# A change to a kernel

A Trainium2 kernel in raw Bass. Each change is traced through the code before it is run; then its result is given, and at the end why.

## The inputs

The reference program's inputs, by name, type and shape:

~~~text
x: float32 [8, 128, 256]
fside_S2_0: float32 [128]
ctx_2048: float32 [8, 128, 256]
mask_SxS2_bc0: bool [128, 128]
mask_BxS2_bk0: bool [8, 128]
L0_attn_Wq: float32 [256, 256]
L0_attn_Wk: float32 [256, 256]
L0_attn_Wv: float32 [256, 256]
L0_attn_Wo: float32 [256, 256]
L0_attn_bo: float32 [256]
L0_xattn_k: float32 [16, 256]
L0_ffn_shared_w1: float32 [2, 256, 176]
L0_ffn_shared_b1: float32 [2, 176]
L0_ffn_shared_w2: float32 [2, 176, 256]
L0_ffn_shared_b2: float32 [2, 256]
L0_ffn_routed_w1: float32 [16, 256, 176]
L0_ffn_routed_b1: float32 [16, 176]
L0_ffn_routed_w2: float32 [16, 176, 256]
L0_ffn_routed_b2: float32 [16, 256]
L0_ffn_centroids: float32 [16, 256]
L0_ffn_bias: float32 [16]
L1_attn_Wq: float32 [256, 256]
L1_attn_bq: float32 [256]
L1_attn_Wk: float32 [256, 256]
L1_attn_bk: float32 [256]
L1_attn_Wv: float32 [256, 256]
L1_attn_bv: float32 [256]
L1_attn_Wo: float32 [256, 256]
L1_attn_bo: float32 [256]
L1_xattn_Wq: float32 [256, 256]
L1_xattn_bq: float32 [256]
L1_xattn_Wk: float32 [64, 256]
L1_xattn_bk: float32 [64]
L1_xattn_Wv: float32 [64, 256]
L1_xattn_bv: float32 [64]
L1_xattn_Wo: float32 [256, 256]
L1_xattn_bo: float32 [256]
L1_ffn_router_w: float32 [32, 256]
L1_ffn_e_bias: float32 [32]
L1_ffn_W_gate: float32 [32, 256, 128]
L1_ffn_W_up: float32 [32, 256, 128]
L1_ffn_W_down: float32 [32, 128, 256]
L1_ffn_shared_gate: float32 [256, 256]
L1_ffn_shared_up: float32 [256, 256]
L1_ffn_shared_down: float32 [256, 256]
~~~

## The kernel

This version passes the check below. Parts that the changes do not touch are left out, as marked.

~~~python
from contextlib import ExitStack
import concourse.bass as bass
from concourse import mybir
from concourse.alu_op_type import AluOpType as ALU
ACT = mybir.ActivationFunctionType
AX = mybir.AxisListType
F32 = mybir.dt.float32
BF16 = mybir.dt.bfloat16
F16 = mybir.dt.float16
U8 = mybir.dt.uint8
U16 = mybir.dt.uint16
P = 128
B = 8
D = 256
DC = D // P
# ... lines 16 to 19 left out
HF = 512
NH = T // HF
CH, CI = 16, 8
NS, NR, FF, KR = 2, 16, 176, 4
# ... lines 24 to 27 left out
GROUP = 32
# ... lines 29 to 31 left out
SC = SLOTS // P
SCALE1 = 2.5
# ... lines 34 to 39 stand in the diff
        def sb(name, shape, dt=F32):
            return ctx.enter_context(nc.sbuf_tensor(name, shape, dt))
        sems = {}
        def S(name):
            if name not in sems:
                sems[name] = ctx.enter_context(nc.semaphore(name))
            return sems[name]
        X = sb("X", [P, B, D])
        xn = sb("xn", [P, B, D])
# ... lines 49 to 51 left out
        wr0 = sb("wr0", [P, 2048])
        WTs = [sb(f"WT{i}", [P, 4, DC, D]) for i in range(2)]
        ident = sb("ident", [P, P])
        identb = sb("identb", [P, P], BF16)
        identh = sb("identh", [P, P], F16)
        causal = sb("causal", [P, P], BF16)
        chgroup = sb("chgroup", [P, P])
        before = sb("before", [P, P], BF16)
        onesb = sb("onesb", [P, P], BF16)
        slot_iota = sb("slot_iota", [P, CAP])
        bbc = sb("bbc", [P, 5, D])
# ... lines 63 to 70 left out
        stats = sb("stats", [P, B, 6])
        mv = sb("mv", [P, B, 2])
# ... lines 73 to 80 stand in the diff
        W2 = R1[:, DC * F0:DC * F0 + NB0 * D].rearrange("p (k d) -> p k d", k=NB0)
# ... lines 82 to 103 stand in the diff
        ub = R2[:, 6144:8192].rearrange("p (b d) -> p b d", b=B)
        wb = R2[:, 12288:14336].rearrange("p (b d) -> p b d", b=B)
# ... lines 106 to 140 left out
        gp1 = wr0[:, 1704:1704 + B * 13].rearrange("p (b e) -> p b e", b=B)
        m81 = wr0[:, 1808:1872].rearrange("p (b e) -> p b e", b=B)
# ... lines 143 to 151 stand in the diff
        big1 = pb1[:, 0:128].rearrange("p (g a) -> p g a", a=2)
        small1 = pb1[:, 128:256].rearrange("p (g a) -> p g a", a=2)
        t1 = pb1[:, 256:320]
        t2 = pb1[:, 320:448].rearrange("p (g a) -> p g a", a=2)
# ... lines 156 to 168 left out
        EW16 = [two_experts(t_) for t_ in (
# ... lines 170 to 174 left out
            PT[:, :, :].rearrange("p a k -> p (a k)"))]
        PS = ctx.enter_context(nc.psum_tensor("PS", [P, 8, 512], F32))
# ... lines 177 to 194 stand in the diff
        def job_list(c):
            one = [(0, 0), (0, 1), (1, 0)] + ([] if c is CROSS else [(1, 1)])
# ... lines 197 to 206 stand in the diff
        GE = 4
        NGR = E1 // GE
# ... lines 209 to 211 left out
        def _(sp):
            tot = {}
            def load(dst, src, sem, **kw):
                tot[sem] = tot.get(sem, 0) + 16
                sp.dma_start(dst, src, **kw).then_inc(S(sem), 16)
# ... lines 217 to 223 left out
            def stack(c):
                scr = qk_scr[ATTENTIONS.index(c)]
                dv = c["dv"]
                tiles = 4 if c is CROSS else 2
                pitch = P // tiles
                for half in range(NH):
                    ts = slice(half * HF, (half + 1) * HF)
                    sp.wait_ge(S(f"att_parked{half}"), past(c, "parked") + 64)
                    for tile in range(tiles):
                        for w, parts in ((0, (0, 0, 1)), (1, (2, 3, 2))):
                            for term, part in enumerate(parts):
                                row = pitch * tile + dv * term
                                if w == 1 and c is CROSS:
                                    src = scr[part, 0:64, ts].rearrange("(g d) t -> d g t", g=8)
                                else:
                                    src = scr[part, :, ts].rearrange("(g s d) t -> s d g t", g=8, s=tiles)[tile]
# ... lines 240 to 251 stand in the diff
            sp.wait_ge(S("att_proj"), 2 * B)
            load(WTs[1][:, :, :, :], A["wt_s1"], "w_s1")
            for e in range(E1):
                if e == WRING:
                    stack(CROSS)
                if e >= WRING and e % GE == 0:
                    sp.wait_ge(S("cwA_lo"), (e - WRING) // GE + 1)
# ... lines 259 to 266 left out
        def _(pool):
            chain = [0]
            def link(ins):
                chain[0] += 1
                ins.then_inc(S("pool_chain"), 1)
                pool.wait_ge(S("pool_chain"), chain[0])
            g = nc.gpsimd
            link(g.memset(mhalf[:, :], -0.5))
# ... lines 275 to 282 stand in the diff
                        rstd_of(stage, b)
                    if b >= 1 and then:
# ... lines 285 to 292 left out
            g.affine_select(out=ident[:, :], in_=ident[:, :], compare_op=ALU.not_equal, fill=1.0, base=0,
                            pattern=[[-1, P]], channel_multiplier=1).then_inc(S("const"), 1)
            def add_row(c, stage, b):
# ... lines 296 to 326 stand in the diff
            g.tensor_copy(identh[:, :], ident[:, :]).then_inc(S("const"), 1)
            band(chgroup, chgroup[:, :].rearrange("p (a i) -> p a i", a=CH), 0, CI - 1,
                 [[-CI, CH], [0, CI]]).then_inc(S("const"), 1)
            link(g.memset(onesb[:, :], 1.0))
            g.affine_select(out=before[:, :], in_=onesb[:, :], compare_op=ALU.is_ge, fill=0.0, base=-1,
# ... lines 332 to 338 stand in the diff
                if h >= 2:
# ... lines 340 to 354 left out
            for half in range(NH):
                pool.wait_ge(S("xn16_hi"), half + 1)
                ts = slice(half * HF, (half + 1) * HF)
                pool.wait_ge(S("x_flat"), B)
                g.tensor_tensor(xn16[:, 1, :, ts], xnT[:, :, ts], xn16[:, 0, :, ts], ALU.subtract).then_inc(S("xn16_lo"), 1)
            for i in range(NH * NB0):
# ... lines 361 to 363 left out
                g.tensor_tensor(w1s[:, i % 4, 1, :, 0:m], W1[:, :, blk * P:blk * P + m], w1s[:, i % 4, 0, :, 0:m],
                                ALU.subtract).then_inc(S("w16_lo"), 1)
                g.tensor_tensor(w2s[0:m, i % 4, 1, :], W2[0:m, blk, :], w2s[0:m, i % 4, 0, :],
                                ALU.subtract).then_inc(S("w16_lo"), 1)
                if i == NB0 + 2:
# ... lines 369 to 376 stand in the diff
                pool.wait_ge(S("xs_hi"), b + 1)
                g.tensor_tensor(xs[1][:, b, :], xn[:, b, :], xs[0][:, b, :], ALU.subtract).then_inc(S("xs_lo"), 1)
            for j in range(NH * DC):
                half, ic = divmod(j, DC)
                pool.wait_ge(S("s_up"), j + 1)
                g.tensor_tensor(hs[:, ic, half * HF:(half + 1) * HF], gact[:, j % 2, :], uact[:, j % 2, :],
                                ALU.mult).then_inc(S("hs"), 1)
# ... lines 384 to 389 left out
        def _(act):
            s = nc.scalar
            chain = [0]
            def link(ins):
                chain[0] += 1
                ins.then_inc(S("act_chain"), 1)
                act.wait_ge(S("act_chain"), chain[0])
# ... lines 397 to 402 left out
            def park(c, half):
                scr = qk_scr[ATTENTIONS.index(c)]
                ts = slice(half * HF, (half + 1) * HF)
# ... lines 406 to 413 left out
            def attention(c, stage):
                n, H, dv, upb = c["n"], c["H"], c["dv"], c["upb"]
                cross = n == "ax"
                xnt(stage)
                act.wait_ge(S("small"), 16)
                for i, (half, w, cc) in enumerate(job_list(c)):
                    m = 64 if cross and w else P
                    act.wait_ge(S("att_qk_ps"), past(c, "qk_ps") + i + 1)
                    s.activation(pair[0:m, 2 * w, cc, half * HF:(half + 1) * HF], bank(i % 4, parts=m), ACT.Identity,
                                 bias=bcol[0:m, c["qb"], 2 * w + cc:2 * w + cc + 1]).then_inc(S("att_qk_hi"), 1)
# ... lines 424 to 455 stand in the diff
            act.dma_start(bbc[:, :, :], A["rows"]).then_inc(S("rows"), 16)
            attention(SELF0, 0)
            xnt(1)
            xnt(2)
            for half in range(NH):
                act.wait_ge(S("xnT_ready"), 2 * B + (half + 1) * B // NH)
                ts = slice(half * HF, (half + 1) * HF)
# ... lines 463 to 531 left out
            for k in range(SC):
                act.wait_ge(S("Y_ps"), k + 1)
                s.activation(Y2[:, 0, k, :], bank(4 + k % 4, D), ACT.Copy,
                             scale=wslot[:, k:k + 1]).then_inc(S("y_hi"), 1)
        @block.vector
        def _(dve):
            v = nc.vector
            chain = [0]
            def link(ins):
# ... lines 541 to 559 stand in the diff
                if stage < 5:
                    dve.wait_ge(S("x_updated"), stage * B + b + 1)
                    variance(b)
# ... lines 563 to 583 stand in the diff
                for i, (half, w, cc) in enumerate(job_list(c)):
                    m = 64 if cross and w else P
                    ts = slice(half * HF, (half + 1) * HF)
                    dve.wait_ge(S("att_qk_hi"), past(c, "qk_hi") + i + 1)
# ... lines 588 to 635 stand in the diff
            for b in range(B):
                v.scalar_tensor_tensor(ub[:, b, :], xn[:, b, :], skip[:, 0:1], CT[:, b, :], ALU.mult,
                                       ALU.mult).then_inc(S("ub"), 1)
            for b in range(B):
                dve.wait_ge(S("skip_ps"), b + 1)
                v.tensor_tensor(wb[:, b, :], CT[:, b, :], bank(4 + b % 2, 256), ALU.mult).then_inc(S("wb_ready"), 1)
            for h in range(CH):
                for m in range(DC):
# ... lines 644 to 647 left out
                    v.tensor_tensor(z, bank(i % 4).rearrange("p (b i j) -> p b i j", b=B, i=CI),
                                    x1.unsqueeze(3).broadcast_to([P, B, CI, CI]), ALU.mult).then_inc(S("z"), 1)
                    dve.wait_ge(S("z"), i + 1)
                    v.tensor_reduce(oT[:, m, :].rearrange("p (b c) -> p b c", b=B)[:, :, h * CI:(h + 1) * CI],
                                    z.rearrange("p b i j -> p b j i"), AX.X, ALU.add).then_inc(S("oT"), 1)
# ... lines 653 to 661 stand in the diff
            link(v.tensor_tensor(sc0[:, :, 0:NR], rs0, bias0[:, :].unsqueeze(1).broadcast_to([P, B, NR]), ALU.add))
# ... lines 663 to 678 left out
            for part in range(3):
                lo = part * GROUP + NS
# ... lines 681 to 685 left out
            for i in range(NH * NB0):
# ... lines 687 to 695 left out
                v.tensor_tensor(hg16[0:m, i % 3, 1, :], hg[0:m, i % 2, :], hg16[0:m, i % 3, 0, :],
                                ALU.subtract).then_inc(S("hg16"), 1)
                if i % NB0 == NB0 - 1:
                    half = i // NB0
                    dve.wait_ge(S("down0"), i + 1)
# ... lines 701 to 709 stand in the diff
            link(v.memset(mk1[:, :, E1:36], NEG))
# ... lines 711 to 811 left out
        def _(pe):
            PRODUCTS = ((0, 0), (0, 1), (1, 0))
            def mm(o_, l, r, start, stop):
                return nc.tensor.matmul(o_, l, r, start=start, stop=stop)
            def tr(o_, i_):
                k = i_.shape[0]
                return nc.tensor.transpose(o_, i_, ident[0:k, 0:k])
            def xnt(stage):
                for b in range(B):
# ... lines 821 to 824 left out
                    for cc in range(DC):
                        ins = tr(PS[:, TURN[stage] + b % 2, cc * P:(cc + 1) * P], xn[:, b, cc * P:(cc + 1) * P])
                    ins.then_inc(S("xnT_ps"), 1)
# ... lines 828 to 834 stand in the diff
                src = ctxT if cross else xnT
                pe.wait_ge(S("xnT_ready"), stage * B + B)
                for i, (half, w, cc) in enumerate(job_list(c)):
                    m = 64 if cross and w else P
                    if i >= 4:
                        pe.wait_ge(S("att_qk"), past(c, "qk") + i - 3)
                    for dc in range(DC):
                        ins = mm(bank(i % 4, parts=m), WT[:, w, dc, cc * P:cc * P + m],
                                 (src if w else xnT)[:, dc, half * HF:(half + 1) * HF], dc == 0, dc == 1)
# ... lines 844 to 932 stand in the diff
                    pe.wait_ge(S("wb_ready"), b - 1)
                mm(bank(4 + b % 2, 256), chgroup[:, :], ub[:, b, :], True, True).then_inc(S("skip_ps"), 1)
# ... lines 935 to 969 left out
            def up(i):
                half, blk = divmod(i, NB0)
                m = P if blk < NB0 - 1 else LAST0
                ts = slice(half * HF, (half + 1) * HF)
# ... lines 974 to 1014 left out
            WT = WTs[1]
            pe.wait_ge(S("w_s1"), 16)
            for j in range(NH * DC):
                half, ic = divmod(j, DC)
                ts = slice(half * HF, (half + 1) * HF)
                if j >= 2:
                    pe.wait_ge(S("s_up"), j - 1)
                for w in range(2):
                    for dc in range(DC):
# ... lines 1024 to 1030 stand in the diff
                    mm(o_, onesb[:, :], selb1[:, b2, :], b2 == 0, False)
                ins = mm(o_, before[:, :], selb1[:, b, :], b == 0, True)
# ... lines 1033 to 1050 left out
            def turn_onehots(k):
# ... lines 1052 to 1055 left out
                o_ = PS[:, 6 + k % 2, :].bitcast(F16)
# ... lines 1057 to 1104 left out
            for b in range(B):
                if b >= 4:
                    pe.wait_ge(S("x_updated"), 5 * B + b - 3)
                o_ = bank(b % 4, D)
# ... lines 1109 to 1116 left out
def lay_out(a):
    import numpy as np
    def wt(*ws):
# ... lines 1120 to 1140 left out
    rows = np.zeros((P, 5, D), np.float32)
# ... lines 1142 to 1152 left out
    gate, up = (a[f"L1_ffn_W_{n}"].reshape(E1, DC, P, I1).transpose(2, 0, 1, 3).reshape(P, E1, DC * I1)
                for n in ("gate", "up"))
# ... lines 1155 to 1165 stand in the diff
        small=small, rows=rows, toe=toe, sel=sel.reshape(3 * GROUP, F0),
        w1=w1.transpose(1, 0, 2).reshape(DC, P, F0).transpose(1, 0, 2),
# ... lines 1168 to 1185 left out
~~~

## The check

Each version is built for the chip and then run in the instruction-level simulator with its race detector on. The run must end, and the outputs must be finite and agree with the reference within bounds. A version can fail by a data race, a semaphore race, a deadlock, NaN or inf, wrong values, a read of memory that it has not written, or a refusal by the build. The simulator fills memory that was never written with NaN and refuses most reads of bytes that still belong to an earlier tile.

## Change 1, to the kernel above

~~~diff
--- before.py
+++ after.py
@@ -34,6 +34,7 @@
 ESPAN = [(0, 11), (11, 22), (22, 32)]
 WRING = 16
 NSMALL = 157 + NB0
+NMASK = B * P + P
 def decoder_kernel(nc, A, out):
     ctx = ExitStack()
     with ctx:
@@ -73,8 +74,10 @@
         rstd = sb("rstd", [P, B])
         veps = sb("veps", [P, B])
         mhalf = sb("mhalf", [P, 1])
-        mx = sb("mx", [P, 2, 8])
-        rec = sb("rec", [P, 2, 32])
+        mx = sb("mx", [P, 4, 8], BF16)
+        rec = sb("rec", [P, 2, 8])
+        nT = sb("nT", [P, 2, 2 * P])
+        negidb = sb("negidb", [P, P], BF16)
         b2cat = sb("b2cat", [NE0, D])
         R1 = sb("R1", [P, DC * F0 + NB0 * D])
         W1 = R1[:, 0:DC * F0].rearrange("p (c f) -> p c f", c=DC)
@@ -82,22 +85,20 @@
         EW = R1[:, 0:WRING * 3 * D].rearrange("p (e w) -> p e w", e=WRING)
         R2 = sb("R2", [P, 16384])
         pair = R2[:, 0:4096].bitcast(F16).rearrange("p (s c t) -> p s c t", s=4, c=DC)
-        Ph = R2[:, 0:2048].bitcast(F16).rearrange("p (n h k) -> p n h k", n=4, h=8)
-        Pl = R2[:, 2048:4096].bitcast(F16).rearrange("p (n h k) -> p n h k", n=4, h=8)
+        PTm = R2[:, 0:4096].rearrange("p (n h q) -> p n h q", n=4, h=8)
         QS = R2[:, 4096:8192].bitcast(F16).rearrange("p (g t) -> p g t", g=8)
         KSa = R1[:, 4096:8192].bitcast(F16).rearrange("p (g t) -> p g t", g=8)
         KSb = R2[:, 8192:12288].bitcast(F16).rearrange("p (g t) -> p g t", g=8)
-        VH = R2[:, 12288:13376].bitcast(F16)
-        VL = R2[:, 13376:14464].bitcast(F16)
-        V16 = [v_.rearrange("p (b h e) -> p b h e", b=B, h=16) for v_ in (VH, VL)]
-        V8 = [v_[:, 0:B * 72].rearrange("p (b h e) -> p b h e", b=B, h=8) for v_ in (VH, VL)]
+        VC = R2[:, 12288:12288 + B * 272].rearrange("p (b w) -> p b w", b=B)
         Toe = R2[:, 8192:12288].rearrange("p (h l) -> p h l", h=CH)
         xmask = R2[:, 14464:14464 + B * P // 2].bitcast(BF16).rearrange("p (b k) -> p b k", b=B)
         att = R2[:, 14976:14976 + 2 * D].rearrange("p (n d) -> p n d", n=2)
-        vf = att
         attT = R2[:, 15488:15488 + D].rearrange("p (c t) -> p c t", c=DC)
-        mk8 = R2[:, 15744:16000].bitcast(U8).rearrange("p (b k) -> p b k", b=B)
-        mq8 = R2[:, 16000:16032].bitcast(U8)
+        m8 = R2[:, 15744:15744 + NMASK // 4].bitcast(U8)
+        mk8 = m8[:, 0:B * P].rearrange("p (b k) -> p b k", b=B)
+        mq8 = m8[:, B * P:B * P + P]
+        LMs = R2[:, 12288:13312].bitcast(BF16).rearrange("p (n h k) -> p n h k", n=2, h=8)
+        LMx = wr0[:, 0:1024].bitcast(BF16).rearrange("p (n h k) -> p n h k", n=2, h=8)
         kv = R2[:, 0:2048].rearrange("p (n c t) -> p n c t", n=2, c=DC)
         zb = R2[:, 2048:4096].rearrange("p (n t) -> p n t", n=4)
         oT = R2[:, 4096:6144].rearrange("p (c t) -> p c t", c=DC)
@@ -143,9 +144,10 @@
         mg1 = wr0[:, 1872:1936].rearrange("p (b e) -> p b e", b=B)
         su1 = wr0[:, 1936:1944]
         rc1 = wr0[:, 1944:1952]
-        Pb = sb("Pb", [P, 2, 8, P])
-        PT = sb("PT", [P, 4, 4 * P])
-        PTh = PT[:, :, :].rearrange("p a k -> p (a k)").bitcast(F16).rearrange("p (n s k) -> p n s k", n=2, s=2)
+        VP = sb("VP", [P, 4096])
+        VS = VP[:, :].rearrange("p (b h e) -> p b h e", b=B, h=16)
+        Pb = VP[:, 0:2048].rearrange("p (a h k) -> p a h k", a=2, h=8)
+        PT = VP[:, 2048:4096].rearrange("p (a k) -> p a k", a=4)
         xs = [PT[:, 2 * n:2 * n + 2, :].rearrange("p a k -> p (a k)").bitcast(F16).rearrange("p (b d) -> p b d", b=B)
               for n in range(2)]
         pb1 = Pb[:, 1, :, :].rearrange("p h k -> p (h k)")
@@ -177,18 +179,18 @@
         def bank(i, n=512, parts=P):
             return PS[0:parts, i, 0:n]
         qk_scr = [nc.dram_tensor(f"qk_scr{i}", (4, D, T), F16, kind="Internal").ap() for i in range(3)]
-        SELF0 = dict(n="a0", H=16, dv=16, upb=2, wt=0, sc=0.25, qb=0, vb=None, ob=0, KS=KSa)
-        SELF1 = dict(n="a1", H=16, dv=16, upb=2, wt=1, sc=0.25, qb=1, vb=1, ob=2, KS=KSb)
-        CROSS = dict(n="ax", H=32, dv=8, upb=4, wt=0, sc=float(8.0 ** -0.5), qb=2, vb=3, ob=4, KS=KSb)
+        SELF0 = dict(n="a0", LM=LMs, H=16, dv=16, upb=2, wt=0, sc=0.25, qb=0, vb=None, ob=0, KS=KSa)
+        SELF1 = dict(n="a1", LM=LMs, H=16, dv=16, upb=2, wt=1, sc=0.25, qb=1, vb=1, ob=2, KS=KSb)
+        CROSS = dict(n="ax", LM=LMx, H=32, dv=8, upb=4, wt=0, sc=float(8.0 ** -0.5), qb=2, vb=3, ob=4, KS=KSb)
         ATTENTIONS = [SELF0, SELF1, CROSS]
         def past(c, event):
             total = 0
             for a in ATTENTIONS[:ATTENTIONS.index(c)]:
                 units = a["upb"] * B
-                total += {"qk_ps": jobs(a), "qk_hi": jobs(a), "qk": jobs(a), "ones": 1,
+                total += {"qk_ps": jobs(a), "qk_hi": jobs(a), "qk": jobs(a),
                           "stacked": 16 * 12 * (2 if a is CROSS else 1), "parked": 16 * 4,
-                          "s": units, "sub": units, "exph": units, "exp": units, "pl": units, "pv": units,
-                          "pt": units, "ptl": units, "pt_ps": 2 * units}.get(event, B)
+                          "s": units, "st": units, "pv": units, "nT": units, "t1": units, "att": units,
+                          "lm": units, "mx": 2 * units, "exp": 2 * units}.get(event, B)
             return total
         def jobs(c):
             return NH * (3 if c is CROSS else 4)
@@ -197,10 +199,12 @@
             return [(half, w, cc) for half in range(NH) for w, cc in one]
         def unit_heads(c, u):
             if c is CROSS:
-                rp, gh = divmod(u % 4, 2)
+                gh, rp = divmod(u % 4, 2)
                 return [(4 * (4 * gh + j) + 2 * rp + k, 32 * (2 * rp + k), 24, 4 * gh + j)
                         for k in range(2) for j in range(4)]
             return [(8 * (u % 2) + 2 * j + k, 64 * k, 48, 4 * (u % 2) + j) for k in range(2) for j in range(4)]
+        def mask_of(c, b):
+            return xmask[:, b, :] if c is CROSS else causal[:, :]
         def kv_head(c, h):
             return h // 4 if c["n"] == "ax" else h
         TURN = [0, 2, 4, 0, 0, 0]
@@ -240,12 +244,11 @@
                                 dst = (QS, c["KS"])[w]
                                 sp.dma_start(dst[row:row + dv, :, ts], src).then_inc(S(f"att_stacked{half}"), 16)
             stack(SELF0)
-            sp.wait_ge(S("att_s"), 2 * B)
+            sp.wait_ge(S("att_st"), 2 * B)
             load(W1[:, :, :], A["w1"], "w_e0")
             load(W2[:, :, :], A["w2"], "w_e0")
             load(b2cat[:, :], A["b2"], "b_e0")
-            load(mq8[:, :], A["mask_q"], "b_ax")
-            load(mk8[:, :, :], A["mask_k"], "b_ax")
+            load(m8[:, :], A["masks"], "b_ax")
             sp.wait_ge(S("att_proj"), B)
             load(WTs[0][:, :, :, :], A["wt_ax"], "w_ax")
             stack(SELF1)
@@ -275,8 +278,9 @@
             def rstd_of(stage, b):
                 pool.wait_ge(S("var_ready"), stage * B + b + 1)
                 link(g.tensor_scalar(veps[:, b:b + 1], mv[:, b, 1:2], EPS, None, ALU.add))
-                g.tensor_tensor(rstd[:, b:b + 1], veps[:, b:b + 1], mhalf[:, :],
-                                ALU.pow).then_inc(S("rstd_ready"), 1)
+                link(g.tensor_tensor(rstd[:, b:b + 1], veps[:, b:b + 1], mhalf[:, :], ALU.pow))
+                g.tensor_scalar(xn[:, b, :], X[:, b, :], mv[:, b, 0:1], rstd[:, b:b + 1], ALU.subtract,
+                                ALU.mult).then_inc(S("ln_done"), 1)
             def rstds(stage, then=None, first=0):
                 for b in range(B + 1):
                     if first <= b < B:
@@ -296,31 +300,33 @@
                 pool.wait_ge(S("rows"), 16)
                 pool.wait_ge(S("ln_done"), stage * B + b + 1)
                 g.tensor_tensor(X[:, b, :], X[:, b, :], bbc[:, c["ob"], :], ALU.add).then_inc(S("x_biased"), 1)
-            def low_parts(c, next_stage, then=None):
-                cross = c is CROSS
-                V, nkv, dv = (V8, 8, 8) if cross else (V16, 16, 16)
-                for b in range(B):
-                    pool.wait_ge(S("att_vh"), past(c, "vh") + b + 1)
-                    g.tensor_tensor(V[1][:, b, :, 0:dv], vf[:, b % 2, 0:nkv * dv].rearrange("p (h e) -> p h e", h=nkv),
-                                    V[0][:, b, :, 0:dv], ALU.subtract).then_inc(S("att_v"), 1)
+            def masks(c, next_stage, then=None):
                 upb = c["upb"]
                 U = upb * B
-                for u in range(U + 9):
-                    if u < U:
-                        pool.wait_ge(S("att_exp"), past(c, "exp") + u + 1)
-                        if u >= 4:
-                            pool.wait_ge(S("att_pt_ps"), past(c, "pt_ps") + 2 * (u - 3))
-                        g.tensor_tensor(Pl[:, u % 4, :, :], Pb[:, u % 2, :, :], Ph[:, u % 4, :, :],
-                                        ALU.subtract).then_inc(S("att_pl"), 1)
-                    if 0 <= u - 7 < U and (u - 7) % upb == upb - 1:
-                        rstd_of(next_stage, (u - 7) // upb)
-                    if 0 <= u - 9 < U and (u - 9) % upb == upb - 1 and then:
-                        then((u - 9) // upb)
+                if c is CROSS:
+                    pool.wait_ge(S("xmask"), 1)
+                else:
+                    pool.wait_ge(S("const"), 4)
+                for t in range(U + 9):
+                    if t < U:
+                        pool.wait_ge(S("att_mx"), past(c, "mx") + 2 * t + 1)
+                        if t >= 2:
+                            pool.wait_ge(S("att_st"), past(c, "st") + t - 1)
+                        g.tensor_tensor(c["LM"][:, t % 2, 0:4, :],
+                                        mx[:, t % 4, 0:4].unsqueeze(2).broadcast_to([P, 4, P]),
+                                        mask_of(c, t // upb).unsqueeze(1).broadcast_to([P, 4, P]),
+                                        ALU.subtract).then_inc(S("att_lm0"), 1)
+                    u = t - 8
+                    if 0 <= u < U and u % upb == upb - 1:
+                        rstd_of(next_stage, u // upb)
+                        if then:
+                            then(u // upb)
             rstds(0, lambda b: add_row(SELF0, 0, b))
             link(g.memset(identb[:, :], 0.0))
             g.affine_select(out=identb[:, :], in_=identb[:, :], compare_op=ALU.not_equal, fill=1.0, base=0,
                             pattern=[[-1, P]], channel_multiplier=1).then_inc(S("const"), 1)
             pool.wait_ge(S("const"), 1)
+            g.tensor_scalar(negidb[:, :], ident[:, :], -1.0, None, ALU.mult).then_inc(S("const"), 1)
             link(g.memset(causal[:, :], 0.0))
             g.affine_select(out=causal[:, :], in_=causal[:, :], compare_op=ALU.is_ge, fill=NEG, base=0,
                             pattern=[[-1, P]], channel_multiplier=1).then_inc(S("const"), 1)
@@ -332,7 +338,7 @@
                             pattern=[[1, P]], channel_multiplier=-1).then_inc(S("const"), 1)
             g.iota(slot_iota[:, :], pattern=[[1, CAP]], base=-1000, channel_multiplier=0,
                    allow_small_or_imprecise_dtypes=True).then_inc(S("const"), 1)
-            low_parts(SELF0, 1)
+            masks(SELF0, 1)
             pool.wait_ge(S("xnT_ready"), 2 * B)
             pool.wait_ge(S("ctx_loaded"), 32)
             for h in range(CH):
@@ -369,8 +375,8 @@
                     for b in range(B // NH):
                         rstd_of(3, b)
             rstds(3, lambda b: add_row(SELF1, 3, b), first=B // NH)
-            low_parts(SELF1, 4, lambda b: add_row(CROSS, 4, b))
-            low_parts(CROSS, 5)
+            masks(SELF1, 4, lambda b: add_row(CROSS, 4, b))
+            masks(CROSS, 5)
             pool.wait_ge(S("att_proj"), 3 * B)
             band(slot_of, slot_of, 0, CAP - 1, [[P, SC], [-CAP, E1]]).then_inc(S("slot_of"), 1)
             for b in range(B):
@@ -424,32 +430,30 @@
                     if i == jobs(c) // NH:
                         park(c, 0)
                 park(c, 1)
-                V, nkv = (V8, 8) if cross else (V16, 16)
-                for b in range(B):
-                    act.wait_ge(S("att_vf"), past(c, "vf") + b + 1)
-                    s.activation(V[0][:, b, :, 0:dv], vf[:, b % 2, 0:nkv * dv].rearrange("p (h e) -> p h e", h=nkv),
-                                 ACT.Copy).then_inc(S("att_vh"), 1)
                 U = upb * B
                 for half in range(NH):
                     act.wait_ge(S(f"att_parked{half}"), past(c, "parked") + 64)
-                for u in range(U + 8):
-                    t = u - 3
-                    if 0 <= t < U:
-                        if t >= 2:
-                            act.wait_ge(S("att_pv"), past(c, "pv") + t - 1)
-                        act.wait_ge(S("att_pt_ps"), past(c, "pt_ps") + 2 * t + 2)
-                        s.activation(PTh[:, t % 2, 1, :], PS[:, 5, :].bitcast(F16), ACT.Copy).then_inc(S("att_ptl"), 1)
-                    if u < U:
-                        act.wait_ge(S("att_sub"), past(c, "sub") + u + 1)
+                for t in range(U + 7):
+                    u = t - 2
+                    if 0 <= u < U:
+                        act.wait_ge(S("att_st"), past(c, "st") + u + 1)
                         if u >= 4:
-                            act.wait_ge(S("att_pt_ps"), past(c, "pt_ps") + 2 * (u - 3) - 1)
-                        s.activation(Ph[:, u % 4, :, :], Pb[:, u % 2, :, :], ACT.Exp, scale=c["sc"]).then_inc(S("att_exph"), 1)
-                        act.wait_ge(S("att_exph"), past(c, "exph") + u + 1)
-                        s.activation(Pb[:, u % 2, :, :], Pb[:, u % 2, :, :], ACT.Exp, scale=c["sc"]).then_inc(S("att_exp"), 1)
-                    f = u - 6
-                    if f >= 0 and f < U and f % upb == upb - 1:
-                        act.wait_ge(S("att_attT_ps"), past(c, "attT_ps") + f // upb + 1)
-                        s.activation(attT[:, :, :], bank(7, 256).rearrange("p (c t) -> p c t", c=DC),
+                            act.wait_ge(S("att_pv"), past(c, "pv") + u - 3)
+                        for k in range(2):
+                            s.activation(PTm[:, u % 4, 4 * k:4 * k + 4, :],
+                                         bank(2 + (2 * u + k) % 3).rearrange("p (h q) -> p h q", h=4),
+                                         ACT.Exp, scale=c["sc"]).then_inc(S("att_exp"), 1)
+                    u = t - 4
+                    if 0 <= u < U:
+                        act.wait_ge(S("att_pv"), past(c, "pv") + u + 1)
+                        if u >= 2:
+                            act.wait_ge(S("att_t1"), past(c, "t1") + u - 1)
+                        w = P if cross else 2 * P
+                        s.activation(nT[:, u % 2, 0:w], bank(5, w), ACT.Copy).then_inc(S("att_nT"), 1)
+                    u = t - 6
+                    if 0 <= u < U and u % upb == upb - 1:
+                        act.wait_ge(S("att_t2"), past(c, "t2") + u // upb + 1)
+                        s.activation(attT[:, :, :], bank(6, 256).rearrange("p (c t) -> p c t", c=DC),
                                      ACT.Copy).then_inc(S("att_attT"), 1)
             act.dma_start(WTs[0][:, :, :, :], A["wt_a0"]).then_inc(S("w_a0"), 16)
             act.dma_start(small[:, :], A["small"]).then_inc(S("small"), 16)
@@ -541,19 +545,9 @@
                 chain[0] += 1
                 ins.then_inc(S("dve_chain"), 1)
                 dve.wait_ge(S("dve_chain"), chain[0])
-            pending = []
             def variance(b):
                 link(v.bn_stats(stats[:, b, :], X[:, b, :]))
                 v.bn_aggr(mv[:, b, :], stats[:, b, :]).then_inc(S("var_ready"), 1)
-                pending.append(b)
-            def normalize():
-                while pending:
-                    b = pending.pop(0)
-                    rstds_seen[0] += 1
-                    dve.wait_ge(S("rstd_ready"), rstds_seen[0])
-                    v.tensor_scalar(xn[:, b, :], X[:, b, :], mv[:, b, 0:1], rstd[:, b:b + 1], ALU.subtract,
-                                    ALU.mult).then_inc(S("ln_done"), 1)
-            rstds_seen = [0]
             def update(b, stage, src):
                 x = X[:, b, :]
                 v.tensor_tensor(x, x, src, ALU.add).then_inc(S("x_updated"), 1)
@@ -563,21 +557,18 @@
             for b in range(B):
                 dve.wait_ge(S(f"x_loaded{b}"), 16)
                 variance(b)
-                if b >= 1:
-                    first = pending.pop()
-                    normalize()
-                    pending.append(first)
-            normalize()
             def attention(c, stage):
                 n, H, dv, upb = c["n"], c["H"], c["dv"], c["upb"]
                 cross = n == "ax"
-                V, nkv = (V8, 8) if cross else (V16, 16)
-                v.memset(V[0][:, :, :, dv:dv + 1], 1.0)
-                v.memset(V[1][:, :, :, dv:dv + 1], 0.0).then_inc(S("att_ones"), 1)
+                if c is SELF0:
+                    v.memset(VS[:, :, :, dv:2 * dv], 1.0)
+                if cross:
+                    link(v.memset(VC, 0.0))
+                    v.memset(VC[:, :, 16:272].rearrange("p b (h e) -> p b h e", h=8)[:, :, :, 8:16], 1.0)
                 dve.wait_ge(S("rows"), 16)
                 dve.wait_ge(S("small"), 16)
                 if cross:
-                    dve.wait_ge(S("b_ax"), 32)
+                    dve.wait_ge(S("b_ax"), 16)
                     link(v.tensor_tensor(xmask[:, :, :], mk8[:, :, :],
                                          mq8[:, :].unsqueeze(1).broadcast_to([P, B, P]), ALU.max))
                     v.tensor_scalar(xmask[:, :, :], xmask[:, :, :], NEG, None, ALU.mult).then_inc(S("xmask"), 1)
@@ -588,48 +579,64 @@
                     v.scalar_tensor_tensor(pair[0:m, 2 * w + 1, cc, ts], bank(i % 4, parts=m),
                                            bcol[0:m, c["qb"], 2 * w + cc:2 * w + cc + 1],
                                            pair[0:m, 2 * w, cc, ts], ALU.add, ALU.subtract).then_inc(S("att_qk"), 1)
+                nkv = 8 if cross else 16
                 for b in range(B):
                     dve.wait_ge(S("att_v_ps"), past(c, "v_ps") + b + 1)
-                    if b >= 2:
-                        dve.wait_ge(S("att_v"), past(c, "v") + b - 1)
+                    if cross:
+                        to = VC[:, b, 16:272].rearrange("p (h e) -> p h e", h=8)[:, :, 0:dv]
+                    else:
+                        to = VS[:, b, :, 0:dv]
+                    of = bank(4 + b % 2, nkv * dv).rearrange("p (h e) -> p h e", h=nkv)
                     if c["vb"] is None:
-                        v.tensor_copy(vf[:, b % 2, :], bank(4 + b % 2, nkv * dv)).then_inc(S("att_vf"), 1)
+                        v.tensor_copy(to, of).then_inc(S("att_v"), 1)
                     else:
-                        v.tensor_tensor(vf[:, b % 2, 0:nkv * dv], bank(4 + b % 2, nkv * dv), bbc[:, c["vb"], 0:nkv * dv],
-                                        ALU.add).then_inc(S("att_vf"), 1)
+                        v.tensor_tensor(to, of, bbc[:, c["vb"], 0:nkv * dv].rearrange("p (h e) -> p h e", h=nkv),
+                                        ALU.add).then_inc(S("att_v"), 1)
                 U = upb * B
-                for u in range(U + 8):
-                    f = u - 5
-                    if 0 <= f < U and f % upb == upb - 1:
-                        b = f // upb
-                        o = bank(6, H * (dv + 1)).rearrange("p (h e) -> p h e", h=H)
-                        dve.wait_ge(S("att_pv"), past(c, "pv") + f + 1)
-                        link(v.reciprocal(rec[:, b % 2, 0:H], o[:, :, dv]))
-                        v.tensor_tensor(att[:, b % 2, :].rearrange("p (h e) -> p h e", h=H), o[:, :, 0:dv],
-                                        rec[:, b % 2, 0:H].unsqueeze(2).broadcast_to([P, H, dv]),
+                if cross:
+                    dve.wait_ge(S("xmask"), 1)
+                else:
+                    dve.wait_ge(S("const"), 4)
+                for t in range(U + 8):
+                    if t < U:
+                        dve.wait_ge(S("att_s"), past(c, "s") + t + 1)
+                        if t >= 4:
+                            dve.wait_ge(S("att_st"), past(c, "st") + t - 3)
+                        for k in range(2):
+                            v.tensor_reduce(mx[:, t % 4, 4 * k:4 * k + 4], bank(k).rearrange("p (h k) -> p h k", h=4),
+                                            AX.X, ALU.max).then_inc(S("att_mx"), 1)
+                        dve.wait_ge(S("att_mx"), past(c, "mx") + 2 * t + 2)
+                        if t >= 2:
+                            dve.wait_ge(S("att_st"), past(c, "st") + t - 1)
+                        v.tensor_tensor(c["LM"][:, t % 2, 4:8, :],
+                                        mx[:, t % 4, 4:8].unsqueeze(2).broadcast_to([P, 4, P]),
+                                        mask_of(c, t // upb).unsqueeze(1).broadcast_to([P, 4, P]),
+                                        ALU.subtract).then_inc(S("att_lm1"), 1)
+                    u = t - 5
+                    if 0 <= u < U:
+                        b = u // upb
+                        dve.wait_ge(S("att_t1"), past(c, "t1") + u + 1)
+                        r = rec[:, u % 2, :]
+                        if cross:
+                            gh, rp = divmod(u % 4, 2)
+                            o = bank(7, P).rearrange("p (j k e) -> p j k e", j=4, k=2)
+                            r = r.rearrange("p (j k) -> p j k", j=4)
+                            to = att[:, b % 2, gh * P:(gh + 1) * P].rearrange("p (j r k d) -> p j r k d", j=4, r=2, k=2)[:, :, rp]
+                        else:
+                            o = bank(7, 2 * P).rearrange("p (k j e) -> p j k e", j=4, k=2)
+                            r = r.rearrange("p (j k) -> p j k", j=4)
+                            to = att[:, b % 2, u % 2 * P:(u % 2 + 1) * P].rearrange("p (j k d) -> p j k d", j=4, k=2)
+                        if u % upb == 0 and b >= 2:
+                            dve.wait_ge(S("att_t2"), past(c, "t2") + b - 1)
+                        link(v.reciprocal(r, o[:, :, :, dv]))
+                        v.tensor_tensor(to, o[:, :, :, 0:dv], r.unsqueeze(3).broadcast_to([P, 4, 2, dv]),
                                         ALU.mult).then_inc(S("att_att"), 1)
-                    if u < U:
-                        sc = PS[:, 2 * (u % 2):2 * (u % 2) + 2, :].rearrange("p a (h k) -> p (a h) k", h=4)
-                        dve.wait_ge(S("att_s"), past(c, "s") + u + 1)
-                        link(v.tensor_reduce(mx[:, u % 2, :], sc, AX.X, ALU.max))
-                        if u >= 2:
-                            dve.wait_ge(S("att_pl"), past(c, "pl") + u - 1)
-                        v.tensor_tensor(Pb[:, u % 2, :, :], sc, mx[:, u % 2, :].unsqueeze(2).broadcast_to([P, 8, P]),
-                                        ALU.subtract).then_inc(S("att_sub"), 1)
-                    t = u - 3
-                    if 0 <= t < U:
-                        if t >= 2:
-                            dve.wait_ge(S("att_pv"), past(c, "pv") + t - 1)
-                        dve.wait_ge(S("att_pt_ps"), past(c, "pt_ps") + 2 * t + 1)
-                        v.tensor_copy(PTh[:, t % 2, 0, :], PS[:, 4, :].bitcast(F16)).then_inc(S("att_pt"), 1)
-                    normalize()
-                    f = u - 7
-                    if 0 <= f < U and f % upb == upb - 1:
-                        b = f // upb
+                    u = t - 7
+                    if 0 <= u < U and u % upb == upb - 1:
+                        b = u // upb
                         dve.wait_ge(S("att_proj"), past(c, "proj") + b + 1)
                         dve.wait_ge(S("x_biased"), [0, 0, 0, 1, 2][stage] * B + b + 1)
-                        update(b, stage, PS[:, 7, 256:512])
-                normalize()
+                        update(b, stage, PS[:, 6, 256:512])
             attention(SELF0, 0)
             dve.wait_ge(S("ctx_loaded"), 32)
             dve.wait_ge(S("ln_done"), 2 * B)
@@ -653,9 +660,7 @@
             for b in range(B):
                 dve.wait_ge(S("convT_ps"), b + 1)
                 dve.wait_ge(S("x_skip"), b + 1)
-                normalize()
                 update(b, 1, bank(6 + b % 2, 256))
-            normalize()
             v.memset(sc0[:, :, NR:20], NEG).then_inc(S("pad0"), 1)
             link(v.memset(G3[:, :, :], 0.0))
             dve.wait_ge(S("score0"), 1)
@@ -701,9 +706,7 @@
                     for t in range(4):
                         b = 4 * half + t
                         dve.wait_ge(S("x_flat"), b + 1)
-                        normalize()
                         update(b, 2, bank(4 + t, 256))
-            normalize()
             attention(SELF1, 3)
             attention(CROSS, 4)
             v.memset(gs1[:, :, NG1:13], NEG)
@@ -828,7 +831,6 @@
             def attention(c, stage):
                 n, H, dv, upb = c["n"], c["H"], c["dv"], c["upb"]
                 cross = n == "ax"
-                V = V8 if cross else V16
                 WT = WTs[c["wt"]]
                 xnt(stage)
                 pe.wait_ge(S(f"w_{n}"), 16)
@@ -844,89 +846,105 @@
                     ins.then_inc(S("att_qk_ps"), 1)
                 for b in range(B):
                     if b >= 2:
-                        pe.wait_ge(S("att_vf"), past(c, "vf") + b - 1)
+                        pe.wait_ge(S("att_v"), past(c, "v") + b - 1)
                     w = 64 if cross else D
                     for dc in range(DC):
                         ins = mm(bank(4 + b % 2, w), src[:, dc, b * P:(b + 1) * P], WT[:, 2, dc, 0:w], dc == 0, dc == 1)
                     ins.then_inc(S("att_v_ps"), 1)
                 per_half = 384 if cross else 192
-                def scores(u):
+                def mask(u):
                     b = u // upb
                     if u % (upb * B // NH) == 0:
                         pe.wait_ge(S(f"att_stacked{u // (upb * B // NH)}"), past(c, "stacked") + per_half)
-                    if u >= 2:
-                        pe.wait_ge(S("att_sub"), past(c, "sub") + u - 1)
-                    p0 = 2 * (u % 2)
-                    mask = xmask[:, b, :] if cross else causal[:, :]
+                    m_ = mask_of(c, b)
                     for k in range(2):
-                        mm(bank(p0 + k), identb[:, :], mask.unsqueeze(1).broadcast_to([P, 4, P]), True, False)
-                    ts = slice(b * P, (b + 1) * P)
+                        if u >= 1:
+                            pe.wait_ge(S("att_mx"), past(c, "mx") + 2 * u + k - 1)
+                        mm(bank(k), identb[:, :], m_.unsqueeze(1).broadcast_to([P, 4, P]), True, False)
+                def scores(u):
+                    ts = slice(u // upb * P, (u // upb + 1) * P)
                     for j in range(4):
                         for k in range(2):
                             _, row, rows, idx = unit_heads(c, u)[4 * k + j]
-                            ins = mm(PS[:, p0 + k, j * P:(j + 1) * P], QS[row:row + rows, idx, ts],
+                            ins = mm(PS[:, k, j * P:(j + 1) * P], QS[row:row + rows, idx, ts],
                                      c["KS"][row:row + rows, idx, ts], False, j == 3)
                     ins.then_inc(S("att_s"), 1)
-                def transposes(u):
-                    for k, src_ in ((0, Ph), (1, Pl)):
-                        pe.wait_ge(S(("att_exph", "att_pl")[k]), past(c, ("exph", "pl")[k]) + u + 1)
-                        if u >= 1:
-                            pe.wait_ge(S(("att_pt", "att_ptl")[k]), past(c, ("pt", "ptl")[k]) + u)
-                        dst = PS[:, 4 + k, :].bitcast(F16)
-                        for j in range(8):
-                            ins = nc.tensor.transpose(dst[:, j * P:(j + 1) * P], src_[:, u % 4, j, :], identh[:, :])
-                        ins.then_inc(S("att_pt_ps"), 1)
+                def less_max(u):
+                    for k in range(2):
+                        i = 2 * u + k
+                        pe.wait_ge(S(f"att_lm{k}"), past(c, "lm") + u + 1)
+                        if i >= 3:
+                            pe.wait_ge(S("att_exp"), past(c, "exp") + i - 2)
+                        for j in range(4):
+                            mm(PS[:, 2 + i % 3, j * P:(j + 1) * P],
+                               c["LM"][:, u % 2, 4 * k + j, :], negidb[:, :], j == 0, False)
+                def scores_by_key(u):
+                    ts = slice(u // upb * P, (u // upb + 1) * P)
+                    for j in range(4):
+                        for k in range(2):
+                            _, row, rows, idx = unit_heads(c, u)[4 * k + j]
+                            ins = mm(PS[:, 2 + (2 * u + k) % 3, j * P:(j + 1) * P], c["KS"][row:row + rows, idx, ts],
+                                     QS[row:row + rows, idx, ts], False, j == 3)
+                    ins.then_inc(S("att_st"), 1)
                 def pv(u):
                     b = u // upb
-                    if u % upb == 0 and b >= 1:
-                        pe.wait_ge(S("att_att"), past(c, "att") + b)
-                    pe.wait_ge(S("att_pt"), past(c, "pt") + u + 1)
-                    pe.wait_ge(S("att_ptl"), past(c, "ptl") + u + 1)
-                    for j, (h, _, _, _) in enumerate(unit_heads(c, u)):
-                        o_ = PS[:, 6, h * (dv + 1):(h + 1) * (dv + 1)]
-                        hi = PTh[:, u % 2, 0, j * P:(j + 1) * P]
-                        lo = PTh[:, u % 2, 1, j * P:(j + 1) * P]
-                        vh, vl = V[0][:, b, kv_head(c, h), :], V[1][:, b, kv_head(c, h), :]
-                        mm(o_, hi, vh, True, False)
-                        mm(o_, hi, vl, False, False)
-                        ins = mm(o_, lo, vh, False, True)
+                    pe.wait_ge(S("att_exp"), past(c, "exp") + 2 * u + 2)
+                    if u >= 1:
+                        pe.wait_ge(S("att_nT"), past(c, "nT") + u)
+                    for k in range(2):
+                        for j in range(4):
+                            h = unit_heads(c, u)[4 * k + j][0]
+                            if cross:
+                                w = 16 + 32 * kv_head(c, h) - 16 * k
+                                ins = mm(PS[32 * j:32 * j + 32, 5, 0:P], VC[:, b, w:w + 32],
+                                         PTm[:, u % 4, 4 * k + j, :], k == 0, k == 1)
+                            else:
+                                ins = mm(PS[32 * j:32 * j + 32, 5, k * P:(k + 1) * P], VS[:, b, h, :],
+                                         PTm[:, u % 4, 4 * k + j, :], True, True)
                     ins.then_inc(S("att_pv"), 1)
                 U = upb * B
-                pe.wait_ge(S("att_vf"), past(c, "vf") + B)
-                pe.wait_ge(S("att_ones"), past(c, "ones") + 1)
-                pe.wait_ge(S("const"), 4)
+                pe.wait_ge(S("att_v"), past(c, "v") + B)
+                pe.wait_ge(S("const"), 5)
                 if cross:
                     pe.wait_ge(S("xmask"), 1)
-                for u in range(U + 8):
-                    if u < U:
-                        scores(u)
-                    if 0 <= u - 3 < U:
-                        transposes(u - 3)
-                    if u == 4:
-                        pe.wait_ge(S("att_v"), past(c, "v") + B)
-                    if 0 <= u - 4 < U:
-                        pv(u - 4)
-                    f = u - 6
-                    if 0 <= f < U and f % upb == upb - 1:
-                        b = f // upb
-                        pe.wait_ge(S("att_att"), past(c, "att") + b + 1)
+                for t in range(U + 8):
+                    if 0 <= t - 2 < U:
+                        less_max(t - 2)
+                    u = t - 7
+                    if 0 <= u < U and u % upb == upb - 1:
+                        pe.wait_ge(S("att_attT"), past(c, "attT") + u // upb + 1)
+                        for cc in range(DC):
+                            ins = mm(PS[:, 6, 256:512], attT[:, cc, :], WT[:, 3, cc, :], cc == 0, cc == 1)
+                        ins.then_inc(S("att_proj"), 1)
+                    u = t - 6
+                    if 0 <= u < U and u % upb == upb - 1:
+                        b = u // upb
+                        pe.wait_ge(S("att_att"), past(c, "att") + u + 1)
                         if b >= 1:
                             pe.wait_ge(S("x_updated"), stage * B + b)
                         for cc in range(DC):
-                            ins = tr(PS[:, 7, cc * P:(cc + 1) * P], att[:, b % 2, cc * P:(cc + 1) * P])
-                        ins.then_inc(S("att_attT_ps"), 1)
-                    f = u - 7
-                    if 0 <= f < U and f % upb == upb - 1:
-                        b = f // upb
-                        pe.wait_ge(S("att_attT"), past(c, "attT") + b + 1)
-                        for cc in range(DC):
-                            ins = mm(PS[:, 7, 256:512], attT[:, cc, :], WT[:, 3, cc, :], cc == 0, cc == 1)
-                        ins.then_inc(S("att_proj"), 1)
+                            ins = tr(PS[:, 6, cc * P:(cc + 1) * P], att[:, b % 2, cc * P:(cc + 1) * P])
+                        ins.then_inc(S("att_t2"), 1)
+                    u = t - 5
+                    if 0 <= u < U:
+                        pe.wait_ge(S("att_nT"), past(c, "nT") + u + 1)
+                        if u >= 1:
+                            pe.wait_ge(S("att_att"), past(c, "att") + u)
+                        for k in range(1 if cross else 2):
+                            ins = tr(PS[:, 7, k * P:(k + 1) * P], nT[:, u % 2, k * P:(k + 1) * P])
+                        ins.then_inc(S("att_t1"), 1)
+                    if t < U:
+                        mask(t)
+                        scores(t)
+                    if 0 <= t - 2 < U:
+                        scores_by_key(t - 2)
+                    if 0 <= t - 4 < U:
+                        pv(t - 4)
             pe.wait_ge(S("const"), 1)
             attention(SELF0, 0)
             pe.wait_ge(S("ctx_loaded"), 32)
             xnt(1)
-            pe.wait_ge(S("const"), 5)
+            pe.wait_ge(S("const"), 6)
             for b in range(B):
                 pe.wait_ge(S("ub"), b + 1)
                 if b >= 2:
@@ -1024,7 +1042,7 @@
                         ins = mm(bank(4 + 2 * (j % 2) + w), WT[:, w, dc, ic * P:(ic + 1) * P], xnT[:, dc, ts], dc == 0, dc == 1)
                 ins.then_inc(S("s_ps"), 1)
             pe.wait_ge(S("selb1"), 1)
-            pe.wait_ge(S("const"), 7)
+            pe.wait_ge(S("const"), 8)
             for b in range(B):
                 o_ = PS[:, 3, b * E1:(b + 1) * E1]
                 for b2 in range(b):
@@ -1155,11 +1173,12 @@
     sel = np.zeros((3, GROUP, F0), np.uint16)
     for e in range(NE0):
         sel[:, e, e * FF:(e + 1) * FF] = 0x3F80
+    mq, mk = a["mask_SxS2_bc0"].view(np.uint8), a["mask_BxS2_bk0"].view(np.uint8)
+    masks = np.concatenate([np.broadcast_to(mk.reshape(1, B * P), (P, B * P)), mq], axis=1)
     return dict(
         x=a["x"].transpose(1, 0, 2), ctx=a["ctx_2048"].transpose(1, 0, 2),
         ctxT=a["ctx_2048"].reshape(T, DC, P).transpose(2, 1, 0),
-        mask_q=a["mask_SxS2_bc0"].view(np.uint8),
-        mask_k=np.broadcast_to(a["mask_BxS2_bk0"].view(np.uint8), (P, B, P)),
+        masks=masks,
         wt_a0=attn("L0_attn"), wt_a1=attn("L1_attn"), wt_ax=attn("L1_xattn"),
         wt_s1=wt(a["L1_ffn_shared_gate"], a["L1_ffn_shared_up"], a["L1_ffn_shared_down"],
                  np.zeros((1, D), np.float32)),
~~~

### Trace

1. Hunks in order.
- NMASK = 1152.
- `mx` becomes [P,4,8] bf16 and `rec` shrinks. `nT` and `negidb` are new.
- `PTm` (R2 0:4096) replaces Ph/Pl. `VC` is R2 12288:14464, `m8` is R2 15744:16032, `LMs` is R2 12288:13312, `LMx` is wr0 0:1024.
- `VP` holds VS, with Pb and PT as its halves.
- `past` and the CROSS order in `unit_heads` change; SP loads one `masks` tensor.
- Pool writes `xn` and the low half of LM. ACT does the exp from banks 2..4, then `nT` and `attT`. DVE does maxima, high LM, reciprocals and updates.
- PE gets mask, scores, less_max, scores_by_key, pv and two transposes, on banks 0..7.
- `const` thresholds rise to 5, 6 and 8.

2. Constants. Pool increments `const` for ident 1, identb 2, negidb 3, causal 4, identh 5, chgroup 6, before 7, slot_iota 8. The new negidb increment sits between identb and causal. Pool and DVE wait 4 (causal present). PE waits 5 for attention, 6 for chgroup and 8 before using `before`. negidb reads ident after `pool.wait_ge(S("const"), 1)`. All thresholds cover their data.

3. Does moving `xn` to Pool lose an order? `rstd_of` waits `var_ready`, links veps and rstd, then writes xn with `ln_done`. The value stage*B+b+1 matches the old count, now from one engine. X is next changed on Pool, as by `add_row`, which waits `ln_done`, or by DVE's `update`, which waits `att_proj`. That projection follows PE's transposes of all eight xn blocks, hence all the Pool reads. Old readers of xn precede the update whose variance raises `var_ready`; DVE's `ub` reads sit earlier on the DVE queue and after `ln_done` 2*B. Nothing printed still needs `rstd_ready` or `pending`.

4. Mask bytes. `m8` is 288 words, so 15744+288 = 16032, inside R2. The host concatenates mk (1024 bytes) and then mq (128), the order in which m8 is sliced. DVE waits 16 for one DMA, and 16 is the full increment. SP's wait on `att_st` 2*B covers scores_by_key, the last reader of KSa, before W1 overwrites R1.

5. Maxima and LM. At t=0 DVE waits `att_s` 1, reduces bank 0 then bank 1, and `att_mx` reaches 2. Pool starts at 1 and reads only mx[0:4]; DVE waits 2 before reading mx[4:8]. At t=4 slot 0 is reused behind `att_st` 1, which came after unit 0's less_max and therefore after both LM writers. LM slot t%2 at t=2 also waits `att_st` 1, so unit 0's reads are over. `past` adds 2*units for mx and units for lm, which matches two reduces and one increment per writer. `tensor_reduce` emits bf16, but a max accumulates nothing; the Trainium skill does not say that the builder objects.

6. Banks 0 and 1. `mask(u)` waits 2u+k-1: for u=1, bank 0 waits 1 and bank 1 waits 2, each the matching reduce. For u=0 the earlier users are QK jobs and xn transposes. PE waits `att_v` B, and DVE raises those only after all its qk reads, each of which waited for ACT's read through `att_qk_hi`. The same wait frees banks 4 and 5.

7. Banks 2..4 rotate with i=2u+k. i=3 reuses bank 2 and waits `att_exp` 1, the exp of i=0; in general i-2 is right. In less_max, j=0 starts and clears the bits of the bank, and j=1..3 overwrite clear columns. scores_by_key then adds everywhere, as the Trainium skill's PSUM page states for matmuls without `first_mm`. Within one unit the two row tiles k write different banks, (2u)%3 and (2u+1)%3, so that page's row-tile collision does not arise between them.

8. Algebra. LM is [q,key]; with negidb the product is mask−mx at [key,q]. KS as stationary and QS as moving gives the scores transposed. Rounding mx to bf16 shifts numerator and denominator alike. Could a fully masked row differ? There LM cancels NEG and leaves plain scores, whereas the old sum carried NEG+s. NEG and the test masks are left out, so this stays a numeric risk.

9. PV, self. Stationary VS is [128,32]: 16 values, 16 ones. Output goes to partitions 32j, columns k*128, bank 5. The second `start` clears bits in the quadrant, but no group accumulates afterwards. Transposed, the columns are (k j e) with e=32 and the sum at 16; `to` is head 8(u%2)+2j+k, matching unit_heads.

10. PV, cross. For k=0 the window begins at 16+32h: v, ones, 16 zeros. For k=1 it begins 16 earlier, on zeros left by the memset or on the leading pad. The last window ends at 16+224+32 = 272. k=0 starts each quadrant and k=1 accumulates, so rows are 32j+16k+e. The destination gh*128+j*32+rp*16+k*8 equals 8h for the new `gh, rp` order. Column tiles at 32j follow the TensorE page of the Trainium skill.

11. Reuse downstream. PTm slot u%4 waits `att_pv` u-3. nT waits `att_t1` u-1, bank 5 waits `att_nT` u, and bank 7 waits `att_att` u. Bank 6 holds both t2 and the projection: the projection waits `att_attT`, and the next t2 waits `x_updated`. att slot b%2 waits `att_t2` b-1. PTm replaces `pair` only after both `att_parked` waits.

12. Can the loops lock? In PE iteration t, less_max needs LM(t-2) and exps of earlier units; t1 (t-5) needs nT from ACT iteration t-1; t2 (t-6) needs DVE iteration t-1; mask needs maxima of t-1. DVE's high LM at t needs `att_st` of unit t-2, issued after scores(t) without waiting on LM(t). Pool at t waits the same, and `rstd_of` for unit t-8 needs DVE iteration t-1. For the tail, U=16: PE projects unit 15 at t=22, ACT's attT is at t=21, DVE updates at 22 and Pool normalises at 23. All lie inside U+8, U+7, U+8 and U+9.

13. Lifetimes. VS ones are written only for SELF0, so SELF1 relies on VP staying untouched through stages 1 and 2. The printed aliases, xs, pb1 and the last entry of EW16, belong to layer 1; lines 156 to 174 are partly left out. Likewise whether wr0 0:1024 is free during CROSS is not printed. LMs gives way to VC only after DVE has waited for SELF1's last projection. DVE's memset of VC is linked before the ones and values are written.

14. Space. Pb plus PT equals VP. nT adds 2048 bytes, negidb 256, and rec drops 192. The total cannot be formed, but growth is about 2 KiB.

15. Weighing. No printed line yields a fault. The residual risks are unseen users of VP or wr0 (F or B) and masked-row numerics (F), then the build (H). The riskiest new access is less_max refilling a bank that ACT still reads, closed by `pe.wait_ge(S("att_exp"), past(c, "exp") + i - 2)`. The forecast is a pass.

Verdict before the run: it passes the check (chance of passing: 73 in 100).

### Result

The version passed the check. It also gave the right result on a Trainium2 chip.

## Why change 1 passed

A near version failed with a data race:

~~~text
RaceCondition: Single-core race (core 0)
WRITE(R1) without proper synchronization with prior op READ(R1) which is PE instruction #553, but this WRITE is only synchronized with PE instructions through #552. The current op is SDMA packets on HWDGE queue of SP (qSPDynamicHW) engines 0,1,2,3,4,5,6,7,8,9,10,11,12,13,14,15 (#38 on engine 0).
Prior Instruction I-4925 :  PE Matmult out=[dt.float32@PS_set+2048:[[4096, 128], [1, 128]]] in=[dt.float16@R2_set+13056:[[32768, 48], [1, 128]], dt.float16@R1_set+13056:[[25472, 48], [1, 128]]] start_tensor_calc=False stop_tensor_calc=False tile_size=(64, 128) tile_position=(0, 0) 
[cut]
~~~

From that version to this one:

~~~diff
--- before.py
+++ after.py
@@ -245,5 +245,5 @@
                                 sp.dma_start(dst[row:row + dv, :, ts], src).then_inc(S(f"att_stacked{half}"), 16)
             stack(SELF0)
-            sp.wait_ge(S("att_s"), 2 * B)
+            sp.wait_ge(S("att_st"), 2 * B)
             load(W1[:, :, :], A["w1"], "w_e0")
             load(W2[:, :, :], A["w2"], "w_e0")
@@ -306,4 +306,6 @@
                 if c is CROSS:
                     pool.wait_ge(S("xmask"), 1)
+                else:
+                    pool.wait_ge(S("const"), 4)
                 for t in range(U + 9):
                     if t < U:
@@ -592,4 +594,8 @@
                                         ALU.add).then_inc(S("att_v"), 1)
                 U = upb * B
+                if cross:
+                    dve.wait_ge(S("xmask"), 1)
+                else:
+                    dve.wait_ge(S("const"), 4)
                 for t in range(U + 8):
                     if t < U:
~~~

The place most easily broken is the release of R1. SELF0 keeps its keys in `KSa` (R1 4096:8192), and SP then loads `W1` and `W2` into R1. Change 1 adds a second reader of those keys: `scores_by_key(t - 2)`, issued after `scores(t)`. So `att_s` no longer marks the last read. The line that keeps the version right is `sp.wait_ge(S("att_st"), 2 * B)`: 16 increments, one for each of SELF0's 16 units, each on the last matmul of its `scores_by_key`.

The near version waited for `att_s` 16, which `scores(15)` raises at t=15; the next PE matmul is the first of `scores_by_key(13)`. The message fits exactly. Output PS_set+2048 is bank 4, and unit 13 with k=0 gives 2 + 26 % 3 = 4. Offset 13056 less 8192 is 4864 = 4·1024 + 768, so idx 4 and b=6, which is unit 13, j=0. PE is synchronized through #552 and the unprotected read is #553. The message does not name the load; the write is likely `W2`.

The deciding rule comes from code and message: a wait releases a buffer only if its increment follows the last reader. In the kernel before the change `scores` was the only printed reader of the keys, so `att_s` sufficed.

The trace in hindsight. The forecast was right. Step 4 decided it: "SP's wait on `att_st` 2*B covers scores_by_key, the last reader of KSa". It did not walk the tail (`scores(15)` and `scores_by_key(13)` share t=15), but the ground is the real one.

Step 3 is false in "DVE's `update`, which waits `att_proj`": stage 1 waits `convT_ps` and `x_skip`, and stage 2 waits `down0` and `x_flat`. Of the updates printed, only those of the attention stages wait `att_proj`.

Step 13 rested on left-out lines for users of VP and wr0, and step 8 left masked rows open. The pass on simulator and chip settles both for the tested inputs, and the build accepted the bf16 maxima of step 5.

To carry over. When a change adds a later reader of a buffer that a DMA will overwrite, check that the DMA's wait counts an increment at or after that new last reader, not one of the earlier reader.
